# A change to a kernel

A Trainium2 kernel in raw Bass. Each change is traced through the code before it is run; then its result is given, and at the end why.

## The inputs

From the reference program:

~~~python
kernel_name = 'mk_xattn_ffn_d2_seqx_r8_e82ec3'
~~~

The reference program's inputs, by name, type and shape:

~~~text
x: float32 [32, 128, 128]
ctx_1024: float32 [32, 128, 128]
mask_BxS2_bf1: bool [32, 128]
L0_xattn_Wq: float32 [128, 128]
L0_xattn_bq: float32 [128]
L0_xattn_Wk: float32 [128, 128]
L0_xattn_bk: float32 [128]
L0_xattn_Wv: float32 [128, 128]
L0_xattn_bv: float32 [128]
L0_xattn_Wo: float32 [128, 128]
L0_xattn_bo: float32 [128]
L0_ffn_waff: float32 [8, 128]
L0_ffn_W1: float32 [8, 128, 512]
L0_ffn_b1: float32 [8, 512]
L0_ffn_W2: float32 [8, 512, 128]
L0_ffn_b2: float32 [8, 128]
L0_ffn_affinity_threshold: float32 []
L1_xattn_ln1_s: float32 [128]
L1_xattn_ln1_b: float32 [128]
L1_xattn_lnc_s: float32 [128]
L1_xattn_lnc_b: float32 [128]
L1_xattn_Wq: float32 [128, 1024]
L1_xattn_Wkv: float32 [128, 2048]
L1_xattn_null_kv: float32 [2, 64]
L1_xattn_Wo: float32 [1024, 128]
L1_xattn_lno_s: float32 [128]
L1_xattn_lno_b: float32 [128]
L1_ffn_w_gate: float32 [512, 128]
L1_ffn_w_up: float32 [512, 128]
L1_ffn_w_down: float32 [128, 512]
~~~

## The kernel

This version passes the check below. Parts that the changes do not touch are left out, as marked.

~~~python
from contextlib import ExitStack
import concourse.bass as bass
from concourse import mybir
ALU = mybir.AluOpType
ACT = mybir.ActivationFunctionType
BF16 = mybir.dt.bfloat16
F32 = mybir.dt.float32
I32 = mybir.dt.int32
U32 = mybir.dt.uint32
AX_X = mybir.AxisListType.X
P = 128
EPS_BLOCK = 1e-5
EPS_L1 = 1e-6
def wait(eng, sem, value):
    if isinstance(value, int) and value <= 0:
        return
    eng.wait_ge(sem, value)
# ... lines 18 to 25 left out
def lead(t):
    return t.bitcast(BF16)[:, 1::2]
def routing_state(nc, space, ctx):
    B, E, G = 32, 8, 8
    def sb(name, shape, dt=F32):
        return space.enter_context(nc.sbuf_tensor("r_" + name, shape, dt))
    def sem(name):
        return ctx.enter_context(nc.semaphore("r_" + name))
# ... lines 34 to 47 left out
def attention_routing_block(nc, ctx, space, consts, x, ctxT, w, wr, x_res, xn2, stats2, psum, dram):
    B, S, D = x.shape
    H = 16
    HD = D // H
# ... lines 52 to 65 left out
    def sb(name, shape, dt=F32):
        return space.enter_context(nc.sbuf_tensor(name, shape, dt))
    def sem(name):
        return ctx.enter_context(nc.semaphore(name))
    negI, ident, mask4, minus_half, half = consts["negI"], consts["ident"], consts["mask4"], consts["minus_half"], consts["half"]
# ... lines 71 to 74 left out
    cT = sb("l0_cT", [P, B, S])
    bn = sb("l0_bn", [P, 2, 6])
    mv = sb("l0_mv", [P, 2, 2])
    rs = sb("l0_rs", [P, 2, 2])
    bn2 = sb("l0_bn2", [P, 2, 6])
    xb = sb("l0_xb", [P, 2, D])
    xn = sb("l0_xn", [P, 2, D])
    xT = sb("l0_xT", [P, 2, S])
    qz = sb("l0_qz", [P, 3, Q4, S])
    kT = sb("l0_kT", [P, 3, S])
# ... lines 85 to 96 left out
    xb_ready, xn_ready, xT_ready = sem("l0_xb_ready"), sem("l0_xn_ready"), sem("l0_xT_ready")
    xt_done, qkv_done = sem("l0_xt_done"), sem("l0_qkv_done")
    qz_ready, kT_ready, v_ready = sem("l0_qz_ready"), sem("l0_kT_ready"), sem("l0_v_ready")
    max_done, mx_ready = sem("l0_max_done"), sem("l0_mx_ready")
    t_done, exp_ready, pv_done = sem("l0_t_done"), sem("l0_exp_ready"), sem("l0_pv_done")
# ... lines 102 to 105 left out
    maxp = [psum[:, i, :] for i in (1, 5)]
    tp = [psum[:, i, :] for i in (2, 3, 4, 7)]
# ... lines 108 to 151 left out
    def pool_part(g, after_setup, before_loop):
# ... lines 153 to 189 left out
            g.wait_ge(rsem["rs2"], 2 * r + 1)
            nc.gpsimd.tensor_tensor(rt["rs2"][:, r:r + 1], rt["vpe"][:, s], minus_half[:, 0:1], ALU.pow).then_inc(rsem["rs2"], 1)
            if r >= SCALED:
                return
            g.wait_ge(rsem["rs2"], 2 * r + 2)
            nc.gpsimd.tensor_scalar(xn2[:, r, :], x_res[:, r, :], stats2[:, r, 0:1], rt["rs2"][:, r:r + 1],
                                    ALU.subtract, ALU.mult).then_inc(rsem["xn2"], 1)
        def denominators(q):
# ... lines 198 to 200 left out
            den_seq, first = rsem["den"], 5 * q
            g.wait_ge(rsem["rs2"], 2 * z)
# ... lines 203 to 206 left out
            nc.gpsimd.tensor_tensor(spread, xnorm, rt["rs2"][:, cols], ALU.mult).then_inc(den_seq, 1)
# ... lines 208 to 259 left out
    def tensor_part(pe, expert_sums_part):
# ... lines 261 to 361 left out
        def values(b):
            wait(pe, x1_stats, 3 * (b - 1) + 1)
            if b == 0:
                pe.wait_ge(rsem["wsum"], 2)
            for k in range(4):
                pe.wait_ge(exp_ready, 4 * b + k + 1)
                for j in range(Q4):
                    last = nc.tensor.matmul(yp[32 * j:32 * j + 32, k * S:(k + 1) * S], v[:, b % 4, Q4 * k + j, :],
                                            pT[:, k, j * S:(j + 1) * S], start=True, stop=True)
                last.then_inc(pv_done, 1)
# ... lines 372 to 397 left out
        for b in range(B):
            s, more = b % 2, b + 2 < B
# ... lines 400 to 447 left out
    def scalar_part(act, after_exps):
# ... lines 449 to 462 left out
        def k_copy(b, s):
            if b == 0:
                act.wait_ge(w_in, N_W)
            act.wait_ge(qkv_done, projected(b, 1))
            wait(act, t_done, 4 * (b - 2))
            nc.scalar.activation(kT[:, b % 3, :], (first_k[b] if b < 2 else xp)[:, S:2 * S], ACT.Identity, bias=bk[:], scale=1.0).then_inc(kT_ready, 1)
        def v_copy(b, s):
            if b <= 1:
                act.wait_ge(rsem["set"], b + 1)
                act.wait_ge(qkv_done, projected(b, 3))
            wait(act, pv_done, 4 * (b - 3))
            nc.scalar.copy(v[:, b % 4, :, 0:HD], (first_v[b] if b < 2 else xp)[:, 3 * S:4 * S].rearrange("p (h d) -> p h d", h=H)).then_inc(v_ready, 1)
# ... lines 475 to 496 left out
        for b in range(B):
            s, first, more = b % 2, b == 0, b + 2 < B
# ... lines 499 to 522 left out
    def vector_part(dve):
# ... lines 524 to 552 left out
        def choose_affinity(q):
            a, z = GROUPS[q]
            cols, n, seq, first = slice(a, z), z - a, rsem["choice"], 10 * q
# ... lines 556 to 561 left out
        def choose_score(q):
            a, z = GROUPS[q]
            cols, n, seq, first = slice(a, z), z - a, rsem["choice"], 10 * q
# ... lines 565 to 570 left out
        def choose_expert(q):
            a, z = GROUPS[q]
            cols, n, seq, first = slice(a, z), z - a, rsem["choice"], 10 * q
# ... lines 574 to 578 left out
        def choose_seen(q):
            a, z = GROUPS[q]
            cols, n, seq, first = slice(a, z), z - a, rsem["choice"], 10 * q
# ... lines 582 to 604 left out
        def locate_rows(q):
            a, z = GROUPS[q]
            cols, n, seq, first = slice(a, z), z - a, rsem["place"], 4 * q
# ... lines 608 to 613 left out
        def locate_position(q):
            a, z = GROUPS[q]
            cols, n, seq, first = slice(a, z), z - a, rsem["place"], 4 * q
# ... lines 617 to 647 left out
            dve.wait_ge(rsem["rs2"], 2 * r + 2)
            dve.wait_ge(rsem["xn2"], r)
            nc.vector.tensor_scalar(xn2[:, r, :], x_res[:, r, :], stats2[:, r, 0:1], rt["rs2"][:, r:r + 1],
                                    ALU.subtract, ALU.mult).then_inc(rsem["xn2"], 1)
# ... lines 652 to 663 left out
        for b in range(B):
            s, more = b % 2, b + 2 < B
# ... lines 666 to 670 left out
                dve.wait_ge(rsem["wsum_done"], 1)
# ... lines 672 to 717 left out
def make_consts(nc, ctx):
    def sb(name, shape, dt=F32):
        return ctx.enter_context(nc.sbuf_tensor(name, shape, dt))
    ready = ctx.enter_context(nc.semaphore("consts_ready"))
    c = dict(ready=ready, ident=sb("ident", [P, P]), negI=sb("negI", [P, P], BF16), identb=sb("identb", [P, P], BF16),
             mask=sb("head_rows", [P, 16]), mask4=sb("group_rows", [P, 4]), minus_half=sb("minus_half", [P, 32]), half=sb("half", [P, 32]))
# ... lines 724 to 749 left out
        self.eng, self.sem, self.n = eng, sem, 0
# ... lines 751 to 754 left out
def expert_block(nc, ctx, space, consts, w, psum, dram, route, l0, pos_g):
    B, D = 32, P
    E, F = 8, 512
    FC = F // P
    G = 4
# ... lines 760 to 765 left out
    SETUP, CONTEXT, RANKS = 6, 8, 9
    def sb(name, shape, dt=F32):
        return space.enter_context(nc.sbuf_tensor("e_" + name, shape, dt))
    def sem(name):
        return ctx.enter_context(nc.semaphore("e_" + name))
    rt, rsem = route
    ident = consts["ident"]
# ... lines 773 to 846 left out
    def pool_part(g, layer1_setup):
# ... lines 848 to 850 left out
        for i in range(NT):
# ... lines 852 to 854 left out
            wait(g, y_done, i - WT + 1)
# ... lines 856 to 865 stand in the diff
    def sums_part(pe, first, end):
        if first == 0:
# ... lines 868 to 870 left out
        for e in range(first, end):
# ... lines 872 to 947 left out
    def scalar_part(act, layer1_setup):
# ... lines 949 to 955 left out
        def gelu(i):
# ... lines 957 to 959 left out
            for c in range(FC):
                last = nc.scalar.activation(hT[:, s, c * P:(c + 1) * P], psum[:, 1 + s, c * P:(c + 1) * P], ACT.Gelu,
                                            bias=w1t[:, slot, F + c:F + c + 1], scale=1.0)
# ... lines 963 to 965 left out
        for i in range(NT):
# ... lines 967 to 969 left out
            if i == 4:
                act.wait_ge(from_dve, LOGIT)
                nc.scalar.activation(red[:, 2:3], red[:, 1:2], ACT.Tanh, scale=0.5).then_inc(from_act, 1)
            q, stage = rank_step(i)
            if stage == 0:
                act.wait_ge(rank_pe, 2 * q + 1)
                nc.scalar.copy(tT[:], chosenT).then_inc(tT_ready, 1)
            if i == CONTEXT + 10:
# ... lines 978 to 983 stand in the diff
            store(i)
    def vector_part(dve, layer1_setup):
# ... lines 986 to 988 left out
        def floor(dst, src, whole, above):
# ... lines 990 to 992 left out
            seq.then(nc.vector.tensor_tensor(dst, dst, above, ALU.subtract))
# ... lines 994 to 1120 left out
def attention_ffn_block(nc, ctx, consts, w, wff, early, x_res, psum, before, gathered, out):
    B, S, D, F = 32, P, P, 512
    FC = F // P
    H, HD = 16, 64
    NP = H // 2
    Q4 = 4
    SCALE = float(H) ** -0.5
    G = P // H
    M = 1.5 * 2.0 ** 23
    FLOOR = 1e-5
    def sb(name, shape, dt=F32):
        return ctx.enter_context(nc.sbuf_tensor("a_" + name, shape, dt))
    def fb(name, shape, dt=F32):
        return ctx.enter_context(nc.sbuf_tensor("f_" + name, shape, dt))
    def sem(name):
        return ctx.enter_context(nc.semaphore("a_" + name))
    def fsem(name):
        return ctx.enter_context(nc.semaphore("f_" + name))
    negI, ident, identb, minus_half = consts["negI"], consts["ident"], consts["identb"], consts["minus_half"]
    Wq, Wk, Wo = early["Wq"], early["Wk"], early["Wo"]
    Wv = sb("Wv", [P, H * HD])
    nk_row, nv_row, nv_col = sb("nk_row", [P, HD]), sb("nv_row", [P, HD]), sb("nv_col", [P, 1])
    lift, lift_col, null_out = sb("lift", [P, 1]), sb("lift_col", [P, 1]), sb("null_out", [P, D])
    s1, b1, sc_, bc = sb("s1", [P, 1]), sb("b1", [P, 1]), sb("sc", [P, 1]), sb("bc", [P, 1])
# ... lines 1145 to 1151 stand in the diff
    rs, rt = sb("rs", [P, 2, 2]), sb("rt", [P, 2, 2])
    xn, cn = sb("xn", [P, 2, D]), sb("cn", [P, 2, D])
    xT, cT, cTm = sb("xT", [P, 2, S]), sb("cT", [P, S]), sb("cTm", [P, 2, S])
    qT, kT = sb("qT", [P, 2, NP, S]), sb("kT", [P, 2, NP, S])
    v = sb("v", [P, 2, H, HD])
    mask_sel = sb("mask_sel", [P, 2, Q4, Q4 * G])
    mxf, mxT = sb("mxf", [P, H]), sb("mxT", [P, 2, S], BF16)
# ... lines 1159 to 1162 left out
    oT = sb("oT", [P, NP, S])
    o = sb("o", [P, D])
    bno, mvo, rso = sb("bno", [P, 6]), sb("mvo", [P, 2]), sb("rso", [P, 2])
    on, on2 = sb("on", [P, D]), sb("on2", [P, D])
    xb = sb("xb", [P, D])
# ... lines 1168 to 1172 left out
    fxn, am, amc, rc = fb("xn", [P, D]), fb("am", [P, 1]), fb("amc", [P, 2]), fb("rc", [P, 1])
    sgh, cc = fb("sgh", [P, 2]), fb("cc", [P, 2])
    xt, xq, xqT = fb("xt", [P, D]), fb("xq", [P, D], BF16), fb("xqT", [P, S], BF16)
    th, gt, h = fb("th", [P, F]), fb("gt", [P, F]), fb("h", [P, F])
# ... lines 1177 to 1182 stand in the diff
    x2_ready, x2_stats = sem("x2_ready"), sem("x2_stats")
    pool_rs, rs_ready, xcn_ready = sem("pool_rs"), sem("rs_ready"), sem("xcn_ready")
    tr_done, xT_ready, cT_ready = sem("tr_done"), sem("xT_ready"), sem("cT_ready")
    xqt_done = sem("xqt_done")
    hq_in = sem("hq_in")
    cTm_ready, sel_ready = sem("cTm_ready"), sem("sel_ready")
    q_done, qT_ready, k_done, kT_ready = sem("q_done"), sem("qT_ready"), sem("k_done"), [sem(f"kT_ready{half}") for half in range(2)]
    v_done, v_ready = sem("v_done"), sem("v_ready")
    max_done, mxf_ready, mx_ready = sem("max_done"), sem("mxf_ready"), sem("mx_ready")
    row_done, row_ready = sem("row_done"), sem("row_ready")
    t_done, exp_ready, pn_ready = sem("t_done"), sem("exp_ready"), sem("pn_ready")
    pv_done, sums_done, den_ready, inverse_seq = (sem(n) for n in ("pv_done", "sums_done", "den_ready", "inverse_seq"))
# ... lines 1195 to 1198 left out
    f_in, wsum_done, wsum_all, w_seq = (fsem(n) for n in ("w_in", "wsum_done", "wsum_all", "w_seq"))
# ... lines 1200 to 1207 left out
    maxp = [psum[:, i, :] for i in (0, 1)]
    tp = [psum[:, i, :] for i in (2, 3)]
    op = [psum[:, i, :] for i in (4, 5)]
    pa, pb = psum[:, 6, :], psum[:, 7, :]
    LAST = B - 3
    gate_bank = {LAST: tp[0], LAST + 1: maxp[1], LAST + 2: tp[0]}
    up_bank = {LAST: tp[1], LAST + 1: maxp[0], LAST + 2: tp[1]}
    xq_bank = {LAST + 1: op[0], LAST + 2: op[1]}
    gate_of, up_of = [[t.get(f, u) for f in range(B)] for t, u in ((gate_bank, pb), (up_bank, pa))]
    xtp = [xq_bank.get(f, pb)[:, 3 * S:4 * S].bitcast(BF16)[:, 0:S] for f in range(B)]
    xcp = [pa if b < 2 else maxp[1] for b in range(B)]
    H_LAST = LAST - 1
    down_of = [pa if f == LAST + 2 else pb for f in range(B)]
    htp = [t.bitcast(BF16)[:, 0:F] for t in down_of]
    r_bank = maxp[1], maxp[0]
    first_keys = ((tp[1], pb), (op[0], maxp[0]))
    first_values = ((tp[0], maxp[1]), (op[1], tp[1]))
# ... lines 1225 to 1235 stand in the diff
    def wait_hq_taken(eng, f):
        if f < H_LAST:
# ... lines 1238 to 1240 left out
    def slot_wait(eng, sems, b):
        eng.wait_ge(sems[b % 2], 16 * (b // 2 + 1))
    def sync_early(sp):
        sp.dma_start(Wq[:], w["Wq"].rearrange("d (n f) -> d n f", n=NP)).then_inc(w_in, 16)
        sp.dma_start(Wk[:], w["Wk"].rearrange("d (n f) -> d n f", n=NP)).then_inc(w_in, 16)
        sp.dma_start(Wo[:], w["Wo"].rearrange("(n p) d -> p n d", p=P)).then_inc(w_in, 16)
    def sync_weights(sp):
        sp.dma_start(Wv[:], w["Wv"]).then_inc(w_in, 16)
# ... lines 1249 to 1254 left out
        sp.dma_start(nk_row[:], w["nk"].partition_broadcast(P)).then_inc(w_in, 16)
        sp.dma_start(nv_row[:], w["nv"].partition_broadcast(P)).then_inc(w_in, 16)
# ... lines 1257 to 1262 stand in the diff
    def sync_part(sp):
        def context(b):
            sp.wait_ge(xcn_ready, b - 1)
            sp.dma_start(cin[:, b % 2, :], w["ctx"][b]).then_inc(cin_ld[b % 2], 16)
# ... lines 1267 to 1269 left out
        def spread(b):
# ... lines 1271 to 1278 left out
            for half in range(2):
                for e in range(2):
                    rows = r_rows.rearrange("(e a i) q -> a e (i q)", a=2, e=2)[half, e]
                    sp.dma_start(r_all[e * HD:(e + 1) * HD, half, :], rows.partition_broadcast(HD)).then_inc(r_spread[half], 16)
        def turn_h(f):
# ... lines 1284 to 1290 stand in the diff
                spread(b)
            if 3 <= b < H_LAST + 3:
                turn_h(b - 3)
            if b + 4 < B:
                context(b + 4)
# ... lines 1296 to 1303 left out
    def pool_part(g):
# ... lines 1305 to 1318 left out
        def first_rsqrt(b):
# ... lines 1320 to 1322 left out
            nc.gpsimd.tensor_tensor(rs[:, b, 0:1], rt[:, b, 0:1], minus_half[:, 0:1], ALU.pow).then_inc(rs_ready, 1)
        def rsqrt(b):
            s = b % 2
            g.wait_ge(x2_stats, 4 * b + 4)
            wait(g, xcn_ready, b - 1)
# ... lines 1328 to 1330 left out
            nc.gpsimd.tensor_tensor(rs[:, s, :], rt[:, s, :], minus_half[:, 0:2], ALU.pow).then_inc(rs_ready, 1)
        def mask_columns(b):
            wait(g, sums_done, b - 1)
            nc.gpsimd.tensor_copy(mask_sel[:, b % 2, :, :].rearrange("p i m -> p (i m)")[:, ::(Q4 + 1) * G],
                                  mask_col[:, b:b + 1].broadcast_to([P, Q4])).then_inc(sel_ready, 1)
# ... lines 1336 to 1342 stand in the diff
            nc.gpsimd.tensor_scalar_add(rso[:, 0:1], mvo[:, 1:2], EPS_L1).then_inc(rso_ready, 1)
            g.wait_ge(rso_ready, 2 * b + 1)
            nc.gpsimd.tensor_tensor(rso[:, 1:2], rso[:, 0:1], minus_half[:, 0:1], ALU.pow).then_inc(rso_ready, 1)
        def x_plus(b):
            g.wait_ge(x2_ready, b + 1)
            wait(g, x3_stats, 5 * (b - 1) + 3)
            nc.gpsimd.tensor_tensor(xb[:], x_res[:, b, :], bo_row[:], ALU.add).then_inc(xb_ready, 1)
        def block_rsqrt(f):
# ... lines 1351 to 1353 left out
            nc.gpsimd.tensor_tensor(rs3[:, f % 2:f % 2 + 1], vpe[:], minus_half[:, 0:1], ALU.pow).then_inc(rs3_ready, 1)
# ... lines 1355 to 1388 left out
        residual(2)
        for b in range(B):
# ... lines 1391 to 1397 stand in the diff
            if b + 2 < B:
                rsqrt(b + 2)
# ... lines 1400 to 1425 left out
    class Setup:
# ... lines 1427 to 1447 left out
        def vector(self, dve):
            dve.wait_ge(sa_done, 1)
            nc.vector.tensor_copy(null_out[:], setup_out).then_inc(setup_done, 1)
            for half in range(2):
                part = Wv[:, 512 * half:512 * half + 512]
# ... lines 1453 to 1455 left out
            for half in range(2):
                part = Wk[:, 4 * half:4 * half + 4, :].rearrange("p n k -> p (n k)")
# ... lines 1458 to 1460 left out
            for half in range(2):
                first, width = Q4 * G * half, Q4 * G
                nc.vector.tensor_tensor(sel[:, half, :], ident[:, first:first + width:G], ident[:, HD + first:HD + first + width:G], ALU.add)
        def null_shift(self, dve, which):
            if which == 0:
                dve.wait_ge(lift_seq, 4)
            weight, null = ((Wk[:].rearrange("p n (e d) -> p (n e) d", e=2), nk_row), (Wv[:].rearrange("p (h d) -> p h d", h=H), nv_row))[which]
            nc.vector.scalar_tensor_tensor(out=weight, in0=null[:].unsqueeze(1).broadcast_to([P, H, HD]), scalar=-1.0 / D, in1=weight,
# ... lines 1469 to 1471 left out
        def masks(self, dve, part):
            bs = slice(8 * part, 8 * part + 8)
            ins = nc.vector.tensor_copy(mask_row[:, bs, :].rearrange("p b s -> p (b s)"), mrow8[:, bs, :].rearrange("p b s -> p (b s)"))
            if part == 0:
                ins.then_inc(wsum_done, 1)
            if part == 3:
# ... lines 1478 to 1504 stand in the diff
                act.wait_ge(wsum_all, 1)
# ... lines 1506 to 1515 stand in the diff
                last = nc.vector.tensor_reduce(wsum[:, i:i + 1], wf[:, i, :], AX_X, ALU.add, apply_absolute_value=True)
            last.then_inc(wsum_done, 1)
        def weight_sums(self, pe):
            nc.tensor.matmul(setup_bank[:, 2 * S:2 * S + 3], early["ones"], wsum[:, 0:3], start=True, stop=True).then_inc(wsum_all, 1)
        def weight_means(self, dve):
            dve.wait_ge(wsum_all, 2)
            dve.wait_ge(cT_ready, 1)
            nc.vector.tensor_scalar(wmean[:, 0:3], setup_bank[:, 2 * S:2 * S + 3], 1.0 / (D * F), FLOOR, ALU.mult, ALU.max).then_inc(w_seq, 1)
# ... lines 1524 to 1528 left out
    def tensor_part(pe):
        pe.wait_ge(setup_done, 4)
        def transposes(b):
            if b <= 1:
                pe.wait_ge(xcn_ready, b + 1)
            if b == 1:
                pe.wait_ge(qT_ready, 1)
# ... lines 1536 to 1542 stand in the diff
            if f < LAST:
                pe.wait_ge(kT_ready[1], f + 4)
# ... lines 1545 to 1548 left out
        def queries(b, half):
            bank = (pa, pb)[half]
            if half == 0:
                if b == 0:
                    pe.wait_ge(xT_ready, 1)
                elif b == 1:
                    pe.wait_ge(xT_ready, 2)
                elif b == 2:
                    pe.wait_ge(qT_ready, 3)
                elif b >= 3:
                    pe.wait_ge(o_stats, 3 * (b - 3) + 1)
            elif b >= 4:
                pe.wait_ge(gt_ready, b - 3)
            elif b == 3:
                pe.wait_ge(v_ready, 2 * b - 1)
            elif b == 0:
                pe.wait_ge(kT_ready[1], 1)
            for i in range(4):
                last = nc.tensor.matmul(bank[:, i * S:(i + 1) * S], Wq[:, 4 * half + i, :], xT[:, b % 2, :], start=True, stop=True)
            last.then_inc(q_done, 1)
# ... lines 1569 to 1581 stand in the diff
                pe.wait_ge(oT_ready, 2 * b + 2)
            if b == B - 1:
# ... lines 1584 to 1593 stand in the diff
        def values(b, half):
            bank = value_bank(b, half)
            if b < 2:
                if b == 1 and half == 0:
# ... lines 1598 to 1614 stand in the diff
                pe.wait_ge(kT_ready[1], 2)
                pe.wait_ge(v_ready, 2)
            elif half == 0 or b < 4:
                pe.wait_ge(kT_ready[half], b + 1)
            if b < 4:
                pe.wait_ge(qT_ready, 2 * b + half + 1)
            if b == 0:
# ... lines 1622 to 1635 stand in the diff
            if b == 0 and half == 0:
                pe.wait_ge(v_ready, 4)
# ... lines 1638 to 1644 stand in the diff
        def maxima_transpose(b, half):
            pe.wait_ge(mx_ready, 2 * b + half + 1)
            if half == 0 and b < 2:
                pe.wait_ge(qT_ready, 2 * b + 2)
            elif half == 0 and b == 2:
                pe.wait_ge(kT_ready[1], 3)
            nc.tensor.matmul((pb, maxp[1])[half][:, 2 * S:3 * S], mx[:, b % 2, :, :].rearrange("p e i -> p (e i)"), negI[:],
                             start=True, stop=True).then_inc(row_done, 1)
        def minus_max(b, half):
            pe.wait_ge(row_ready, 2 * b + half + 1)
            if half == 1:
                pe.wait_ge(exp_ready, 4 * b + 2)
            for i in range(4):
                for e in range(2):
                    r = slice(e * HD, (e + 1) * HD)
                    last = nc.tensor.matmul(tp[e][:, i * S:(i + 1) * S], sel[r, half, i:i + 1].to_broadcast([HD, P]), mxT[r, half, :],
                                            start=(half == 1 and i == 0), stop=(half == 0 and i == 3), skip_group_check=True)
            if half == 0:
                last.then_inc(t_done, 1)
# ... lines 1664 to 1675 stand in the diff
            if b < 4:
                pe.wait_ge(sel_ready, b + 1)
# ... lines 1678 to 1728 left out
        def down(f):
# ... lines 1730 to 1737 left out
            for c in range(FC):
                last = nc.tensor.matmul(down_of[f][:, 0:D], hqT[:, c * S:(c + 1) * S], wq[:, 2, c * D:(c + 1) * D],
                                        start=(c == 0), stop=(c == FC - 1))
            last.then_inc(down_done, 1)
        for b in range(2):
            keys(b, 0)
            keys(b, 1)
# ... lines 1745 to 1754 stand in the diff
            f = b - 3 if b >= 3 else None
            if b == 0:
# ... lines 1757 to 1760 left out
            if b >= 5:
                down(b - 5)
# ... lines 1763 to 1771 stand in the diff
            minus_max(b, 1)
# ... lines 1773 to 1779 stand in the diff
            if f is not None:
                up_part(f)
            if not more:
                down(b - 4)
# ... lines 1784 to 1790 stand in the diff
            if b >= 1:
                output(b - 1)
            if b >= 2:
                xq_transpose(b - 2)
            if more:
# ... lines 1796 to 1817 left out
    def scalar_part(act):
        act.wait_ge(w_in, N_W)
        act.wait_ge(setup_done, 4)
        def xc_copy(b):
# ... lines 1822 to 1828 stand in the diff
            act.wait_ge(xqt_done, f + 1)
            wait(act, up_done, f)
            nc.scalar.copy(xqT[:], xtp[f]).then_inc(xqT_ready, 1)
        def exps(b, half):
            act.wait_ge(t_done, 2 * b + half + 1)
            for e in range(2):
                if half == 0:
                    wait(act, sums_done, b)
                else:
                    wait(act, pv_done, 2 * b)
                nc.scalar.activation(pT[:, 2 * half + e, :], tp[e], ACT.Exp, scale=SCALE).then_inc(exp_ready, 1)
        def maxima_copy(b, half):
            act.wait_ge(row_done, 2 * b + half + 1)
            nc.scalar.copy(mxT[:, half, :], (pb, maxp[1])[half][:, 2 * S:3 * S]).then_inc(row_ready, 1)
        def reciprocal_copy(half):
# ... lines 1844 to 1846 left out
            nc.scalar.copy(r_all[:, half, :], r_bank[half]).then_inc(row_ready, 1)
        def null_exp(b):
            act.wait_ge(row_ready, 2 * b + 2)
            wait(act, den_ready, b)
            nc.scalar.activation(pnT[:], mxT[:, 1, :], ACT.Exp, scale=SCALE).then_inc(pn_ready, 1)
        def k_copy(b):
            act.wait_ge(k_done, 2 * b + 2)
            wait(act, t_done, 2 * (b - 1))
            nc.scalar.copy(kT[:, b % 2, 4:8, :].rearrange("p n k -> p (n k)"), key_bank(b, 1)).then_inc(kT_ready[1], 1)
        def q_copy(b, half):
            act.wait_ge(q_done, 2 * b + half + 1)
            wait(act, t_done, 2 * (b - 1))
# ... lines 1859 to 1866 stand in the diff
            wait(act, gt_ready, f)
            nc.scalar.activation(th[:], gate_of[f], ACT.Tanh, scale=sgh[:, f % 2:f % 2 + 1]).then_inc(th_ready, 1)
        def h_scale(f):
# ... lines 1870 to 1873 left out
            nc.scalar.activation(ht[:], h[:], ACT.Identity, scale=hr[:], bias=big_m[:]).then_inc(ht_ready, 1)
        def h_copy(f):
            act.wait_ge(htr_done, f - H_LAST + 1)
            wait(act, down_done, f)
            nc.scalar.copy(hqT[:], htp[f]).then_inc(hqT_ready, 1)
        for b in range(2):
            v_copy(b, 0)
            v_copy(b, 1)
# ... lines 1882 to 1885 left out
        for b in range(B):
            more = b + 1 < B
# ... lines 1888 to 1890 left out
            exps(b, 0)
# ... lines 1892 to 1910 stand in the diff
            if not more:
# ... lines 1912 to 1930 left out
        h_copy(f + 2)
# ... lines 1932 to 1937 stand in the diff
            nc.vector.bn_stats(bn[:, s, 0, :], x_res[:, b, :]).then_inc(x2_stats, 1)
            dve.wait_ge(x2_stats, 4 * b + 2)
            wait(dve, rs_ready, b - 1)
            nc.vector.bn_aggr(mv[:, s, 0, :], bn[:, s, 0, :]).then_inc(x2_stats, 1)
            nc.vector.bn_aggr(mv[:, s, 1, :], bn[:, s, 1, :]).then_inc(x2_stats, 1)
        def first_stats(b):
            dve.wait_ge(x2_ready, b + 1)
            nc.vector.bn_stats(bn[:, b, 0, :], x_res[:, b, :]).then_inc(x2_stats, 1)
            dve.wait_ge(x2_stats, 5 + 2 * b)
            nc.vector.bn_aggr(mv[:, b, 0, :], bn[:, b, 0, :]).then_inc(x2_stats, 1)
        def first_norm(b):
            dve.wait_ge(x2_stats, 6 + 2 * b)
            dve.wait_ge(rs_ready, b + 1)
            nc.vector.tensor_scalar(xn[:, b, :], x_res[:, b, :], mv[:, b, 0, 0:1], rs[:, b, 0:1], ALU.subtract, ALU.mult).then_inc(xcn_ready, 1)
        def norm(b):
            s = b % 2
# ... lines 1954 to 1966 stand in the diff
                                    psum[:, 0:2, :].rearrange("p e (h t) -> p e h t", h=Q4), AX_X, ALU.max).then_inc(mxf_ready, 2)
            dve.wait_ge(mxf_ready, 2 * (2 * b + half + 1))
            if half == 0:
                wait(dve, t_done, 2 * (b - 1))
# ... lines 1971 to 2011 left out
        def weight_signs(i):
# ... lines 2013 to 2018 left out
            ins = nc.vector.tensor_scalar(wq[:, i, :], wf[:, i, :], 1.0, None, ALU.min)
# ... lines 2020 to 2061 left out
        def finish(f):
# ... lines 2063 to 2066 left out
            nc.vector.scalar_tensor_tensor(out=x4[:, f % 2, :], in0=down_of[f][:, 0:D], scalar=hd[:, f % 2:f % 2 + 1],
                                           in1=x_res[:, f, :], op0=ALU.mult, op1=ALU.add).then_inc(x4_ready, 1)
        for b in range(2):
            k_copy(b, 0)
# ... lines 2071 to 2077 stand in the diff
            more = b + 1 < B
            f = b - 3 if b >= 3 else None
# ... lines 2080 to 2083 left out
                finish(b - 5)
            if b + 2 < B:
# ... lines 2086 to 2092 stand in the diff
            if b + 2 < B:
                norm(b + 2)
# ... lines 2095 to 2097 left out
            if more:
# ... lines 2099 to 2102 left out
            if not more:
# ... lines 2104 to 2135 left out
def two_layers(nc, d, out):
    B = 32
# ... lines 2138 to 2140 left out
    with ExitStack() as ctx:
        def sb(name, shape, dt=F32):
            return ctx.enter_context(nc.sbuf_tensor(name, shape, dt))
        x_res = sb("x_res", [P, B, P])
# ... lines 2145 to 2147 left out
        psum = ctx.enter_context(nc.psum_tensor("psum", [P, 8, 512], F32))
# ... lines 2149 to 2200 left out
def kernel(x, ctx_1024, mask_BxS2_bf1, L0_xattn_Wq, L0_xattn_bq, L0_xattn_Wk, L0_xattn_bk, L0_xattn_Wv, L0_xattn_bv,
# ... lines 2202 to 2211 left out
    H, inner = 16, L1_xattn_Wq.shape[1]
    B, S, D = x.shape
    E, F = L0_ffn_b1.shape
# ... lines 2215 to 2240 left out
~~~

## The check

Each version is built for the chip and then run in the instruction-level simulator with its race detector on. The run must end, and the outputs must be finite and agree with the reference within bounds. A version can fail by a data race, a semaphore race, a deadlock, NaN or inf, wrong values, a read of memory that it has not written, or a refusal by the build. The simulator fills memory that was never written with NaN and refuses most reads of bytes that still belong to an earlier tile.

## Change 1, to the kernel above

~~~diff
--- before.py
+++ after.py
@@ -856,10 +856,13 @@
             nc.gpsimd.tensor_copy(w2t[:, i % WT, :], at(by_expert, e)).then_inc(w2_ready, 1)
             if i == CONTEXT + 4:
                 layer1_setup.context_rsqrt(g)
+                layer1_setup.third_rsqrt(g)
             if i == CONTEXT + 13:
                 layer1_setup.mask_context(g, 0)
             if i == CONTEXT + 17:
                 layer1_setup.mask_context(g, 1)
+            if i == CONTEXT + 22:
+                layer1_setup.mask_context(g, 2)
     def rank_step(i):
         k = i - RANKS
         return (k // 3, k % 3) if 0 <= k < 3 * NG else (None, None)
@@ -978,6 +981,8 @@
                 layer1_setup.context_copy(act, 0)
             if i == CONTEXT + 15:
                 layer1_setup.context_copy(act, 1)
+            if i == CONTEXT + 20:
+                layer1_setup.context_copy(act, 2)
             if i >= 2:
                 store(i - 2)
         for i in range(NT - 2, NT):
@@ -1145,7 +1150,8 @@
     so_row, bo_row = sb("so_row", [P, D]), sb("bo_row", [P, D])
     mask8, mask_col = sb("mask8", [P, B], mybir.dt.uint8), sb("mask_col", [P, B])
     mrow8, mask_row = sb("mrow8", [P, B, S], mybir.dt.uint8), sb("mask_row", [P, B, S], BF16)
-    cin = sb("cin", [P, 2, D])
+    cin, cin2 = sb("cin", [P, 2, D]), sb("cin2", [P, D])
+    bn2, mv2, rs2, cn2, cTm2 = sb("bn2", [P, 6]), sb("mv2", [P, 2]), sb("rs2", [P, 2]), sb("cn2", [P, D]), sb("cTm2", [P, S])
     wf = fb("wf", [P, 3, F])
     bn = sb("bn", [P, 2, 2, 6])
     mv = sb("mv", [P, 2, 2, 2])
@@ -1177,6 +1183,13 @@
     hm, hmc, hr, hd = fb("hm", [P, 1]), fb("hmc", [P, 2]), fb("hr", [P, 1]), fb("hd", [P, 2])
     ht, hq, hqT = fb("ht", [P, F]), fb("hq", [P, F], BF16), fb("hqT", [P, F], BF16)
     x4 = fb("x4", [P, 2, D])
+    kT2, v2 = sb("kT2", [P, NP, S]), sb("v2", [P, H, HD])
+    def keys_of(b):
+        return kT2 if b == 2 else kT[:, b % 2, :, :]
+    def values_of(b):
+        return v2 if b == 2 else v[:, b % 2, :, :]
+    def context_of(b):
+        return cTm2[:] if b == 2 else cTm[:, b % 2, :]
     w_in, p_set, setup_done = sem("w_in"), sem("p_set"), sem("setup_done")
     sa_done = sem("sa_done")
     cin_ld = [sem(f"cin_ld{s}") for s in range(2)]
@@ -1225,11 +1238,11 @@
     setup_bank = tp[1]
     lift_bank = (tp[1], op[0]), (pa, pb)
     setup_out = op[1][:, 0:D]
-    lift_seq = sem("lift_seq")
+    lift_seq, third_seq = sem("lift_seq"), sem("third_seq")
     def key_bank(b, half):
-        return first_keys[b][half] if b < 2 else pb if half else maxp[0]
+        return first_keys[b][half] if b < 2 else op[half] if b == 2 else pb if half else maxp[0]
     def value_bank(b, half):
-        return first_values[b][half] if b < 2 else pa if half else pb
+        return first_values[b][half] if b < 2 else op[half] if b == 2 else pa if half else pb
     denP = maxp[0][:, 0:S]
     r_rows = nc.dram_tensor("a_r_rows", (H, S), F32, kind="Internal").ap()
     y, y_in, pos_g, gather_src = gathered["y"], gathered["sems"], gathered["pos_g"], gathered["src"]
@@ -1257,6 +1270,7 @@
         sp.dma_start(nv_col[:], w["nv2"]).then_inc(w_in, 16)
         for b in range(2):
             sp.dma_start(cin[:, b, :], w["ctx"][b]).then_inc(cin_ld[b], 16)
+        sp.dma_start(cin2[:], w["ctx"][2]).then_inc(cin_ld[0], 16)
         sp.dma_start(wf[:, 0, :], wff["gateT"]).then_inc(f_in, 16)
         sp.dma_start(wf[:, 1, :], wff["upT"]).then_inc(f_in, 16)
         sp.dma_start(wf[:, 2, :].rearrange("p (c d) -> p c d", c=FC), wff["downT"].rearrange("(c p) d -> p c d", p=P)).then_inc(f_in, 16)
@@ -1284,7 +1298,6 @@
             sp.wait_ge(hq_ready, f + 1)
             wait(sp, down_done, f)
             sp.dma_start_transpose(hqT[:].rearrange("p (c q) -> p c q", c=FC), hq[:]).then_inc(hq_in, 16)
-        context(2)
         context(3)
         for b in range(B):
             if b + 1 < B:
@@ -1336,7 +1349,7 @@
         def mask_context(b):
             g.wait_ge(cT_ready, b + 1)
             wait(g, v_done, 2 * (b - 1))
-            nc.gpsimd.tensor_tensor(cTm[:, b % 2, :], cT[:], mask_row[:, b, :], ALU.mult).then_inc(cTm_ready, 1)
+            nc.gpsimd.tensor_tensor(context_of(b), cT[:], mask_row[:, b, :], ALU.mult).then_inc(cTm_ready, 1)
         def out_rsqrt(b):
             g.wait_ge(o_stats, 3 * b + 3)
             wait(g, x3_stats, 5 * (b - 1) + 1)
@@ -1391,7 +1404,7 @@
             if b >= 2:
                 x_plus(b - 2)
                 out_rsqrt(b - 2)
-            if 1 <= b and b + 1 < B:
+            if 2 <= b and b + 1 < B:
                 mask_context(b + 1)
             if b + 1 < B:
                 mask_columns(b + 1)
@@ -1478,27 +1491,37 @@
                 ins.then_inc(setup_done, 1)
         def context_stats(self, dve):
             for b in range(2):
-                slot_wait(dve, cin_ld, b)
+                dve.wait_ge(cin_ld[b], 32 - 16 * b)
                 nc.vector.bn_stats(bn[:, b, 1, :], cin[:, b, :]).then_inc(x2_stats, 1)
+            nc.vector.bn_stats(bn2[:], cin2[:]).then_inc(third_seq, 1)
             for b in range(2):
                 dve.wait_ge(x2_stats, b + 1)
                 nc.vector.bn_aggr(mv[:, b, 1, :], bn[:, b, 1, :]).then_inc(x2_stats, 1)
+            dve.wait_ge(third_seq, 1)
+            nc.vector.bn_aggr(mv2[:], bn2[:]).then_inc(third_seq, 1)
         def context_rsqrt(self, g):
             g.wait_ge(x2_stats, 4)
             nc.gpsimd.tensor_scalar_add(rt[:, :, 1], mv[:, :, 1, 1], EPS_L1).then_inc(pool_rs, 2)
             g.wait_ge(pool_rs, 2)
             nc.gpsimd.tensor_tensor(rs[:, :, 1], rt[:, :, 1], minus_half[:, 0:2], ALU.pow).then_inc(pool_rs, 1)
+        def third_rsqrt(self, g):
+            g.wait_ge(third_seq, 2)
+            nc.gpsimd.tensor_scalar_add(rs2[:, 0:1], mv2[:, 1:2], EPS_L1).then_inc(third_seq, 1)
+            g.wait_ge(third_seq, 3)
+            nc.gpsimd.tensor_tensor(rs2[:, 1:2], rs2[:, 0:1], minus_half[:, 0:1], ALU.pow).then_inc(third_seq, 1)
         def context_norms(self, dve):
             dve.wait_ge(pool_rs, 3)
             for b in range(2):
                 nc.vector.tensor_scalar(cn[:, b, :], cin[:, b, :], mv[:, b, 1, 0:1], rs[:, b, 1:2],
                                         ALU.subtract, ALU.mult).then_inc(wsum_done, 1)
+            dve.wait_ge(third_seq, 4)
+            nc.vector.tensor_scalar(cn2[:], cin2[:], mv2[:, 0:1], rs2[:, 1:2], ALU.subtract, ALU.mult).then_inc(wsum_done, 1)
         def context_transposes(self, pe, bank_free):
             pe.wait_ge(*bank_free)
-            pe.wait_ge(wsum_done, 4)
+            pe.wait_ge(wsum_done, 5)
             for b in range(2):
-                last = nc.tensor.transpose(setup_bank[:, b * S:(b + 1) * S], cn[:, b, :], ident[:])
-            last.then_inc(wsum_all, 1)
+                nc.tensor.transpose(setup_bank[:, b * S:(b + 1) * S], cn[:, b, :], ident[:])
+            nc.tensor.transpose(setup_bank[:, 3 * S:4 * S], cn2[:], ident[:]).then_inc(wsum_all, 1)
         def context_copy(self, act, b):
             if b == 0:
                 act.wait_ge(w_in, N_W)
@@ -1506,10 +1529,11 @@
             else:
                 act.wait_ge(cTm_ready, b)
                 act.wait_ge(w_seq, 1)
-            nc.scalar.activation(cT[:], setup_bank[:, b * S:(b + 1) * S], ACT.Identity, bias=1.0, scale=1.0).then_inc(cT_ready, 1)
+            first = b * S if b < 2 else 3 * S
+            nc.scalar.activation(cT[:], setup_bank[:, first:first + S], ACT.Identity, bias=1.0, scale=1.0).then_inc(cT_ready, 1)
         def mask_context(self, g, b):
             g.wait_ge(cT_ready, b + 1)
-            nc.gpsimd.tensor_tensor(cTm[:, b, :], cT[:], mask_row[:, b, :], ALU.mult).then_inc(cTm_ready, 1)
+            nc.gpsimd.tensor_tensor(context_of(b), cT[:], mask_row[:, b, :], ALU.mult).then_inc(cTm_ready, 1)
         def weight_magnitudes(self, dve):
             dve.wait_ge(f_in, 3 * 16)
             for i in range(3):
@@ -1536,7 +1560,7 @@
             elif b >= 2:
                 pe.wait_ge(mxf_ready, 4 * (b - 1) + 2)
             last = nc.tensor.transpose(xcp[b][:, 0:S], xn[:, b % 2, :], ident[:])
-            if b >= 2:
+            if b >= 3:
                 last = nc.tensor.transpose(xcp[b][:, S:2 * S], cn[:, b % 2, :], ident[:])
             last.then_inc(tr_done, 1)
         def xq_transpose(f):
@@ -1569,13 +1593,17 @@
         def keys(b, half):
             bank = key_bank(b, half)
             if half == 0:
-                pe.wait_ge(cTm_ready, b + 1)
+                pe.wait_ge(cTm_ready, max(b + 1, 3))
                 if b == 0:
                     pe.wait_ge(w_seq, 1)
-            elif b >= 2:
+                elif b == 2:
+                    pe.wait_ge(kT_ready[0], 2)
+            elif b == 2:
+                pe.wait_ge(v_ready, 3)
+            elif b >= 3:
                 pe.wait_ge(qT_ready, 2 * b + 2)
             for i in range(4):
-                last = nc.tensor.matmul(bank[:, i * S:(i + 1) * S], Wk[:, 4 * half + i, :], cTm[:, b % 2, :], start=True, stop=True)
+                last = nc.tensor.matmul(bank[:, i * S:(i + 1) * S], Wk[:, 4 * half + i, :], context_of(b), start=True, stop=True)
             last.then_inc(k_done, 1)
         def output(b):
             if b >= B - 2:
@@ -1584,10 +1612,8 @@
                 pe.wait_ge(o_stats, 3 * (b - 1) + 1)
             elif b >= 2:
                 pe.wait_ge(h_ready, b - 1)
-            elif b == 1:
-                pe.wait_ge(v_ready, 2 * (b + 1) + 2)
             else:
-                pe.wait_ge(qT_ready, 5)
+                pe.wait_ge(qT_ready, 2 * b + 5)
             for p in range(NP):
                 last = nc.tensor.matmul(pa[:, 0:D], oT[:, p, :], Wo[:, p, :], start=(p == 0), stop=(p == NP - 1))
             last.then_inc(out_done, 1)
@@ -1598,17 +1624,16 @@
                     pe.wait_ge(*before[0])
                 if b == 1 and half == 1:
                     pe.wait_ge(kT_ready[0], 1)
+            elif b == 2:
+                pe.wait_ge(kT_ready[half], 3)
             elif half == 0:
                 if b >= 5:
                     pe.wait_ge(x4_ready, b - 4)
                 elif b >= 3:
                     pe.wait_ge(xqT_ready, b - 2)
-            elif b + 1 < B:
-                if b < 3:
-                    pe.wait_ge(qT_ready, 2 * (b + 1) + 1)
-            else:
+            elif b + 1 == B:
                 pe.wait_ge(o_stats, 3 * (b - 2) + 1)
-            nc.tensor.matmul(bank, cTm[:, b % 2, :], Wv[:, 512 * half:512 * half + 512], start=True, stop=True).then_inc(v_done, 1)
+            nc.tensor.matmul(bank, context_of(b), Wv[:, 512 * half:512 * half + 512], start=True, stop=True).then_inc(v_done, 1)
         def max_scores(b, half):
             if b == 0 and half == 0:
                 pe.wait_ge(kT_ready[0], 2)
@@ -1622,14 +1647,16 @@
                 wait(pe, mxf_ready, 2 * half)
             if half == 1:
                 wait(pe, den_ready, b)
-                if 1 <= b and b + 1 < B:
+                if b == 1:
+                    pe.wait_ge(xT_ready, 3)
+                elif 2 <= b and b + 1 < B:
                     pe.wait_ge(cT_ready, b + 2)
                 elif b == B - 1:
                     pe.wait_ge(mxf_ready, 4 * b + 2)
             for i in range(4):
                 for e in range(2):
                     r, p = slice(e * HD, (e + 1) * HD), 4 * half + i
-                    last = nc.tensor.matmul(maxp[e][:, i * S:(i + 1) * S], lead(qT[r, b % 2, p, :]), lead(kT[r, b % 2, p, :]),
+                    last = nc.tensor.matmul(maxp[e][:, i * S:(i + 1) * S], lead(qT[r, b % 2, p, :]), lead(keys_of(b)[r, p, :]),
                                             start=True, stop=True)
             last.then_inc(max_done, 1)
         def scores(b, half):
@@ -1638,7 +1665,7 @@
             for i in range(4):
                 for e in range(2):
                     r, p = slice(e * HD, (e + 1) * HD), 4 * half + i
-                    last = nc.tensor.matmul(tp[e][:, i * S:(i + 1) * S], kT[r, b % 2, p, :], qT[r, b % 2, p, :],
+                    last = nc.tensor.matmul(tp[e][:, i * S:(i + 1) * S], keys_of(b)[r, p, :], qT[r, b % 2, p, :],
                                             start=(half == 0 and i == 0), stop=(half == 1 and i == 3), skip_group_check=True)
             if half == 1:
                 last.then_inc(t_done, 1)
@@ -1664,12 +1691,12 @@
         def weighted(b, half):
             if b < 4:
                 pe.wait_ge(exp_ready, 4 * b + 2 * half + 2)
-                pe.wait_ge(v_ready, 2 * b + half + 1)
+                pe.wait_ge(v_ready, 2 * max(b, 2) + half + 1)
             wait(pe, oT_ready, 2 * (b - 1) + half + 1)
             for i in range(Q4):
                 for j in range(Q4):
                     e, part = j // 2, slice(32 * (j % 2), 32 * (j % 2) + 32)
-                    last = nc.tensor.matmul(op[half][32 * j:32 * j + 32, i * S:(i + 1) * S], v[:, b % 2, 8 * half + 4 * e + i, part],
+                    last = nc.tensor.matmul(op[half][32 * j:32 * j + 32, i * S:(i + 1) * S], values_of(b)[:, 8 * half + 4 * e + i, part],
                                             pT[:, 2 * half + e, i * S:(i + 1) * S], start=True, stop=True)
             last.then_inc(pv_done, 1)
         def sums(b):
@@ -1745,10 +1772,14 @@
         for b in range(2):
             values(b, 0)
             values(b, 1)
+        keys(2, 0)
         transposes(0)
+        keys(2, 1)
         queries(0, 0)
         queries(0, 1)
         max_scores(0, 0)
+        values(2, 0)
+        values(2, 1)
         maxima_transpose(0, 0)
         for b in range(B):
             more = b + 1 < B
@@ -1763,9 +1794,9 @@
             if more:
                 queries(b + 1, 0)
             maxima_transpose(b, 1)
-            if b >= 2:
+            if b >= 3:
                 values(b, 0)
-            if b >= 1 and more:
+            if b >= 2 and more:
                 keys(b + 1, 0)
             if f is not None:
                 gate_part(f)
@@ -1773,7 +1804,7 @@
             scores(b, 1)
             if more:
                 max_scores(b + 1, 0)
-            if b >= 2:
+            if b >= 3:
                 values(b, 1)
             if more:
                 queries(b + 1, 1)
@@ -1784,7 +1815,7 @@
             weighted(b, 0)
             weighted(b, 1)
             sums(b)
-            if b >= 1 and more:
+            if b >= 2 and more:
                 keys(b + 1, 1)
             if b + 2 < B:
                 transposes(b + 2)
@@ -1822,7 +1853,7 @@
             act.wait_ge(tr_done, b + 1)
             wait(act, q_done, 2 * (b - 1))
             nc.scalar.activation(xT[:, b % 2, :], xcp[b][:, 0:S], ACT.Identity, bias=b1[:], scale=s1[:]).then_inc(xT_ready, 1)
-            if b >= 2:
+            if b >= 3:
                 wait(act, cTm_ready, b)
                 nc.scalar.activation(cT[:], xcp[b][:, S:2 * S], ACT.Identity, bias=1.0, scale=1.0).then_inc(cT_ready, 1)
         def xq_copy(f):
@@ -1859,8 +1890,9 @@
             nc.scalar.copy(qT[:, b % 2, 4 * half:4 * half + 4, :].rearrange("p n q -> p (n q)"), (pa, pb)[half]).then_inc(qT_ready, 1)
         def v_copy(b, half):
             act.wait_ge(v_done, 2 * b + half + 1)
-            wait(act, pv_done, 2 * (b - 1))
-            nc.scalar.copy(v[:, b % 2, 8 * half:8 * half + 8, :].rearrange("p h d -> p (h d)"), value_bank(b, half)).then_inc(v_ready, 1)
+            if b != 2:
+                wait(act, pv_done, 2 * (b - 1))
+            nc.scalar.copy(values_of(b)[:, 8 * half:8 * half + 8, :].rearrange("p h d -> p (h d)"), value_bank(b, half)).then_inc(v_ready, 1)
         def gate_tanh(f):
             act.wait_ge(gate_done, f + 1)
             act.wait_ge(sg_ready, 2 * f + 2)
@@ -1892,19 +1924,23 @@
             if more:
                 q_copy(b + 1, 0)
             maxima_copy(b, 1)
-            if b >= 2:
+            if b == 0:
+                v_copy(2, 0)
+            if b >= 3:
                 v_copy(b, 0)
             if f is not None:
                 gate_tanh(f)
             null_exp(b)
             exps(b, 1)
-            if b >= 2:
+            if b == 0:
+                v_copy(2, 1)
+            if b >= 3:
                 v_copy(b, 1)
             if more:
                 q_copy(b + 1, 1)
             if f is not None:
                 h_scale(f)
-            if b >= 1 and more:
+            if b >= 2 and more:
                 k_copy(b + 1)
             if b + 2 < B:
                 xc_copy(b + 2)
@@ -1932,6 +1968,13 @@
     def vector_part(dve):
         def stats(b):
             s = b % 2
+            if b == 2:
+                dve.wait_ge(x2_ready, b + 1)
+                nc.vector.bn_stats(bn[:, s, 0, :], x_res[:, b, :]).then_inc(x2_stats, 2)
+                dve.wait_ge(x2_stats, 4 * b + 2)
+                wait(dve, rs_ready, b - 1)
+                nc.vector.bn_aggr(mv[:, s, 0, :], bn[:, s, 0, :]).then_inc(x2_stats, 2)
+                return
             slot_wait(dve, cin_ld, b)
             nc.vector.bn_stats(bn[:, s, 1, :], cin[:, s, :]).then_inc(x2_stats, 1)
             dve.wait_ge(x2_ready, b + 1)
@@ -1954,13 +1997,17 @@
             dve.wait_ge(x2_stats, 4 * b + 4)
             dve.wait_ge(rs_ready, b + 1)
             dve.wait_ge(tr_done, b - 1)
-            nc.vector.tensor_scalar(xn[:, s, :], x_res[:, b, :], mv[:, s, 0, 0:1], rs[:, s, 0:1], ALU.subtract, ALU.mult)
+            ins = nc.vector.tensor_scalar(xn[:, s, :], x_res[:, b, :], mv[:, s, 0, 0:1], rs[:, s, 0:1], ALU.subtract, ALU.mult)
+            if b == 2:
+                ins.then_inc(xcn_ready, 1)
+                return
             nc.vector.tensor_scalar(cn[:, s, :], cin[:, s, :], mv[:, s, 1, 0:1], rs[:, s, 1:2],
                                     ALU.subtract, ALU.mult).then_inc(xcn_ready, 1)
         def k_copy(b, half):
             dve.wait_ge(k_done, 2 * b + half + 1)
-            wait(dve, t_done, 2 * (b - 1))
-            nc.vector.tensor_copy(kT[:, b % 2, 4 * half:4 * half + 4, :].rearrange("p n k -> p (n k)"), key_bank(b, half)).then_inc(kT_ready[half], 1)
+            if b != 2:
+                wait(dve, t_done, 2 * (b - 1))
+            nc.vector.tensor_copy(keys_of(b)[:, 4 * half:4 * half + 4, :].rearrange("p n k -> p (n k)"), key_bank(b, half)).then_inc(kT_ready[half], 1)
         def maxima(b, half):
             dve.wait_ge(max_done, 2 * b + half + 1)
             nc.vector.tensor_reduce(mxf[:, 8 * half:8 * half + 8].rearrange("p (e h) -> p e h", e=2),
@@ -2071,7 +2118,9 @@
             k_copy(b, 1)
         first_stats(0)
         first_norm(0)
+        k_copy(2, 0)
         first_stats(1)
+        k_copy(2, 1)
         first_norm(1)
         maxima(0, 0)
         for b in range(B):
@@ -2086,7 +2135,7 @@
                 stats(b + 2)
             if b >= 2:
                 out_norm(b - 2)
-            if b >= 1 and more:
+            if b >= 2 and more:
                 k_copy(b + 1, 0)
             if f is not None:
                 gate_multiply(f)
~~~

### Trace

1. The hunks, in order.
- Expert `pool_part`: `third_rsqrt` at CONTEXT+4, `mask_context(g, 2)` at CONTEXT+22 (30).
- Expert `scalar_part`: `context_copy(act, 2)` at CONTEXT+20 (28).
- New SBUF: `cin2`, `bn2`, `mv2`, `rs2`, `cn2`, `cTm2`, `kT2`, `v2`, with `keys_of`, `values_of`, `context_of`.
- New `third_seq`. Keys and values of b=2 use `op[half]`, where keys used maxp[0]/pb and values pb/pa.
- DMA of `cin2` on `cin_ld[0]`; `context(2)` removed.
- Pool loop masks from b=2.
- Setup: stats, rsqrt, norm, transpose and copy of a third context; `wsum_done` target 5.
- PE: `transposes`, `keys`, `output`, `values`, `max_scores`, `scores`, `weighted` get new waits or operands; keys/values of b=2 move before the loop.
- ACT: `xc_copy(2)` loses its cT part, `v_copy(2, *)` moves to trip 0, `k_copy` starts at trip 2.
- DVE: `stats(2)` and `norm(2)` lose the context half; `k_copy(2, 0)` moves before the loop, and `k_copy(2, 1)` is added there.

2. Context load. `cin_ld[0]` gets 16 from cin slot 0 and 16 from `cin2`. The first wait is `32 - 16 * b`: 32 for slot 0 and 16 for slot 1. Can a shared count pass early? The Trainium skill warns of partial counts when two DMAs share a semaphore, but 32 is the full sum of both, so both have landed. `context(4)` brings it to 48, and `slot_wait` for b=4 asks 16*3=48. Closed.

3. `third_seq`: bn_stats 1, bn_aggr 2, the Pool add 3, pow 4, and DVE waits 4 before `cn2`. Each consumer waits for its producer. `wsum_done`: masks 1, magnitudes 1, norms 3, total 5, as awaited.

4. `x2_stats`: setup gives 4 and first_stats brings it to 8. `stats(2)` adds 2 to reach 10, waits 4*2+2=10, and adds 2 to reach 12. `rsqrt(2)` and `norm(2)` wait 12. The old context columns of `mv` slot 0 remain written. `xcn_ready` reaches 3 in `norm(2)`, which `context(4)` needs.

5. Setup bank tp[1]. The third transpose takes columns 3S:4S, and the weight sums take 2S:2S+3. `context_copy(2)` waits `cTm_ready` 2 and `w_seq` 1, so DVE's read of the bank is over. PE's next printed write there, `keys(0, 0)`, waits `cTm_ready >= max(1, 3)`, which follows `cT_ready` 3. Closed, apart from the lift lines, which are left out. NT is also left out; 30 has to lie below it.

6. Start of PE. `keys(2, 0)` into op[0] waits `kT_ready[0]` 2, DVE's copy of keys(1,0) out of op[0]. `keys(2, 1)` into op[1] waits `v_ready` 3, the copy of values(1,0). DVE's `k_copy(2, 0)` waits `k_done` 5, and `k_copy(2, 1)` waits 6. `keys(2, 1)` stands behind `transposes(0)`, needing `xcn_ready` 1 from `first_norm(0)`, which DVE issues before `k_copy(2, 0)`. No cycle.

7. `values(2, half)` waits `kT_ready[half]` 3, so op[half] is free. ACT copies these in trip 0 to `v_ready` 5 and 6. `weighted(0, half)` waits `2 * max(b, 2) + half + 1`, which is 5 or 6, before overwriting op[half]. Closed.

8. Slots. `k_copy(3, 0)` into kT slot 1 waits `t_done` 4, and `v_copy(3, 0)` waits `pv_done` 4. Pool's `mask_context(3)` waits `v_done` 4, after all readers of cTm slot 1. `xc_copy(3)` waits `cTm_ready` 3 before rewriting cT. All hold.

9. Bank pa. Trip 1 `output(0)` waits `qT_ready` 5, the copy of queries(2,0). Trip 2 `output(1)` waits 7, the copy of queries(3,0). values(2,1) has left pa. Closed. On maxp[1], `max_scores(1, 1)` waits `xT_ready` 3, the only read of `transposes(2)`'s output. Closed.

10. Bank pb, waits that leaned on the moved work. `queries(3, 1)` waits `v_ready` 5, now met early. Its earlier pb user is the maxima row of (2,0), whose copy raises `row_ready` to 5, which `minus_max(2, 0)` awaits. Values(2,0) is not in pb any more. Closed.

11. The other such wait is in `maxima_transpose`, unchanged: `elif half == 0 and b == 2: pe.wait_ge(kT_ready[1], 3)`. It writes `pb[:, 2 * S:3 * S]`. In the old version `keys(2, 1)` wrote pb after `pe.wait_ge(qT_ready, 2 * b + 2)`, that is 6, so `kT_ready[1]` 3 implied that ACT's `q_copy(2, 1)` had read pb. Now keys(2,1) is in op[1], waits `v_ready` 3, and `kT_ready[1]` reaches 3 before the loop. Does anything else order `q_copy(2, 1)` before this write?

12. Trip b=1 on PE: `max_scores(2, 0)`, then `queries(2, 1)` filling all four S columns of pb, then:
- `weighted(1, *)`: `exp_ready` 6 and 8, `v_ready` 5 and 6, `oT_ready` 1 and 2. ACT issues `exps(1, 1)` before `q_copy(2, 1)`, so 8 does not cover it.
- `sums(1)`: the printed wait is `sel_ready` from Pool; its tail is left out.
- `keys(2, 1)`, which held the wait for `qT_ready` 6, is gone from this trip.
- `transposes(3)`: `mxf_ready` 4*2+2=10, from DVE's maxima(2,0).
- `output(0)`: `oT_ready` 2 and `qT_ready` 5, the copy of half 0 only.
- `xq_transpose` starts at trip 2, so its wait on `kT_ready[1]` 4 is not there yet.
The call of `maxima_transpose(2, 0)` is itself left out. The prologue order and the need of `minus_max(2, 0)` for `row_ready` 5 place it at the end of trip 1, in the `if more:` after these calls.

13. Its own `mx_ready` 5 comes from DVE after `max_scores(2, 0)`, which asked for `qT_ready` 5 and was issued before `queries(2, 1)`. ACT's signal after `q_copy(2, 1)` in trip 1 is `xT_ready`/`cT_ready` 4 from `xc_copy(3)`. PE first asks for `cT_ready` 4 in `max_scores(2, 1)`, in trip 2. Pool no longer masks a context in trip 1, and it carries no such order either. No printed line puts `qT_ready` 6 ahead of the write.

14. For b=0 and b=1 the same function waits `qT_ready` 2 and 4 explicitly. For b=3, `xq_transpose(0)` waits `kT_ready[1]` 4, and keys(3,1) is still in pb behind `qT_ready` 8. Only b=2 lost its cover. ACT's copy reads the whole bank, 2S:3S included, while PE may write those columns. The Trainium skill (PSUM page) says that engines run unsynchronised on one bank and quadrant collide, so this is also a bank conflict.

15. Weighing. Counts, slots, banks op[0]/op[1] and the new setup chain hold. Added SBUF is about 9.5 KiB per partition; the total cannot be formed. The one fault found is the stale wait in `maxima_transpose(2, 0)`. The copy will often finish first in time, so values may be right, but nothing printed orders the read and the write. The forecast is a data race on pb between ACT's `q_copy(2, 1)` and PE's `maxima_transpose(2, 0)`, with the left-out tail of `sums` as the remaining doubt.

Verdict before the run: it fails with a data race (chance of passing: 17 in 100).

### Result

The version failed with a data race.

~~~text
PsumBankConflict: PSUM bank conflict (core 0): PE WRITE(psum) and the earlier Activation READ(psum) both use PSUM bank 7, partitions 0-31, and nothing orders them: the earlier instruction is Activation instruction #616 and engine PE is only synchronized with Activation instructions through #615.
Prior Instruction I-14347 : ACT TensorCopy wait:S[a_t_done]>=2 out=[dt.float32@a_qT_set+512:[[2048, 128], [1, 512]]] in=[dt.float32@psum_set+3584:[[4096, 128], [1, 512]]]  update:S[a_qT_ready]++1
Current Instruction I-8125 :  PE Matmult wait:S[a_kT_ready1]>=3 out=[dt.float32@psum_set+3840:[[4096, 128], [1, 128]]] in=[dt.bfloat16@negI_set:[[128, 128], [1, 128]], dt.bfloat16@a_mx_set:[[256, 128], [1, 128]]] start_tensor_calc=True stop_tensor_calc=True tile_size=(128, 128) tile_position=(0, 0)  update:S[a_row_done]++1
~~~

## Trying a fix

Steps 11 to 14 found it. Activation #616 is `q_copy(2, 1)` reading bank 7 (`pb`); the PE Matmult is `maxima_transpose(2, 0)`, whose `kT_ready[1]` 3 is now early. It needs `qT_ready` 6; `values(2, 1)` already awaits the key count.

~~~diff
--- before.py
+++ after.py
@@ -1672,8 +1672,6 @@
         def maxima_transpose(b, half):
             pe.wait_ge(mx_ready, 2 * b + half + 1)
-            if half == 0 and b < 2:
+            if half == 0 and b < 3:
                 pe.wait_ge(qT_ready, 2 * b + 2)
-            elif half == 0 and b == 2:
-                pe.wait_ge(kT_ready[1], 3)
             nc.tensor.matmul((pb, maxp[1])[half][:, 2 * S:3 * S], mx[:, b % 2, :, :].rearrange("p e i -> p (e i)"), negI[:],
                              start=True, stop=True).then_inc(row_done, 1)
~~~

`qT_ready` 6 is raised by the very copy that reads `pb`, so the matmul follows it. ACT reaches that copy after `queries(2, 1)`, which PE has already issued, so no cycle is seen. The dropped key wait is repeated by `values(2, 1)`. The banks and slots of later trips recount cleanly; the doubt is a second stale wait in a left-out line that this race hid. Chance of passing: 82 in 100.

The patched version passed the check.

The run confirms that `qT_ready` 6 closes the conflict and that no second fault stops the check; the patched version was not run on a chip. The patch cures the fault. It gives up only the overlap of this matmul with ACT's copy out of `pb`, which was never safe, and keeps the whole change. `transposes(3)` follows `queries(2, 1)` on PE and could carry the same wait; that rests on the inferred place of the `maxima_transpose(2, 0)` call behind it, and was not run.

## Why change 1 failed

The deciding rule is on the Trainium skill's PSUM page: guard PSUM by bank and quadrant, since two engines colliding there raise an error and reads return wrong data. Before the change the moved matmul's own wait carried the order, and the count awaited here passed it on. On a chip an overlap would do harm, and PE could also overwrite query columns not yet copied.

The trace in hindsight. The forecast before the run was right. Steps 11 to 13 decided it: they name the bank, both instructions and the lost `qT_ready` 6.

Step 12 is false in "`output(0)`: `oT_ready` 2". That wait stands under `if b >= B - 2:`, so with B = 32 it applies from b = 30; `output(0)` waits only `qT_ready` 5. The slip does not affect the finding.

The failing run settles the doubt about the left-out tail of `sums`: nothing there orders PE behind the copy. The place of the `maxima_transpose(2, 0)` call was inferred from left-out lines, and the message agrees with it. The patched version changes only the waits of this function, so the other closures stand in the simulator.

To carry over. When a matmul is moved to another PSUM bank or issued earlier, list every wait on the semaphore its copy raises, and check whether such a wait also stood for an order on the old bank that the moved instruction's own wait used to carry.
